# A change to a kernel

A Trainium2 kernel in raw Bass. Each change is traced through the code before it is run; then its result is given, and at the end why.

## The inputs

From the reference program:

~~~python
kernel_name = 'mk_conv_seq_d2_conv_nchw256_7ca1c2'
~~~

The reference program's inputs, by name, type and shape:

~~~text
x: float32 [4, 256, 64, 64]
L0_conv_w1: float32 [16, 256]
L0_conv_b1: float32 [16]
L1_conv_weights: float32 [256, 256, 3, 3]
L1_conv_gamma: float32 [256]
L1_conv_beta: float32 [256]
~~~

## The kernel

This version passes the check below. Parts that the changes do not touch are left out, as marked.

~~~python
from contextlib import ExitStack
import numpy as np
import concourse.bass as bass
from concourse import mybir
F32 = mybir.dt.float32
F32R = mybir.dt.float32r
BF16 = mybir.dt.bfloat16
I16 = mybir.dt.int16
ALU = mybir.AluOpType
ACT = mybir.ActivationFunctionType
AX = mybir.AxisListType
ds = bass.ds
NB, C, H, W = 4, 256, 64, 64
N = H * W
CT = C // 128
KF = 16
KE = 3 * KF
KS = KE + 2
S0 = 64
MT = N // 128
QC = 512
QT = QC // 128
CH = N // QC
NT = NB * CH
GM = 2
G = MT // GM
NG = NT * G
GW = GM * QC
SU = 2 * G
LAG = 24
RP = 3
SL = N // 512
FW = 512
FU = N // (2 * FW)
XP = 6
XB = 3
XG = MT // 4
DEN = 10.0
EPS = 1e-5
TAPS = 9
PW = W + 2
UR = 16
UN = H // UR
UP = UR // 2
VK = 4
VLEN = VK * CT * UP * PW
PADLEN = CT * (UR + 2) * PW
def v_view(t):
    return t[:, 0:VLEN].rearrange("p (k c r w) -> p k c r w", k=VK, c=CT, w=PW)
def pad_view(t):
    return t[:, 0:PADLEN // 2].bitcast(BF16).rearrange("p (c r w) -> p c r w", c=CT, w=PW)
def load_x2(sp, x2d, b, to, sems):
    view = x2d.rearrange("(b t p n) -> b t p n", t=CT, p=128, n=N)
    per = UR * W
    for k in range(UN):
        for c in range(CT):
            sp.dma_start(to[:, c, k * per:(k + 1) * per], view[b, c, :, k * per:(k + 1) * per]
                         ).then_inc(sems[k], 16)
def sign_unit(nc, act, b, u, r, r_in, due, pads, signed, tiles=range(CT)):
    lo, hi = max(u * UR - 1, 0), min((u + 1) * UR + 1, H)
    for k in range(lo // UR, (hi - 1) // UR + 1):
        act.wait_ge(r_in[k], due)
    row = lo - (u * UR - 1)
    for c in tiles:
        nc.scalar.activation(pads[u % 2][:, c, row:row + hi - lo, 1:1 + W],
                             r[:, c, lo * W:hi * W].rearrange("p (h w) -> p h w", w=W),
                             ACT.Sign).then_inc(signed, 1)
def transform_unit(nc, pad, v, v_done):
    d = [pad[:, :, k:k + 2 * UP - 1:2, :] for k in range(4)]
    nc.gpsimd.tensor_tensor(v[:, 0], d[0], d[2], ALU.subtract)
    nc.gpsimd.tensor_tensor(v[:, 1], d[1], d[2], ALU.add)
    nc.gpsimd.tensor_tensor(v[:, 2], d[2], d[1], ALU.subtract)
    nc.gpsimd.tensor_tensor(v[:, 3], d[1], d[3], ALU.subtract).then_inc(v_done, 1)
def attention(nc, x, xt, w1r, cols, wn, wt, rd, x2d, T0, shared):
    xn, An, Bn, fw, tab, wk, al, sems = shared
    w_in, w_signed, wk_done, al_done, r0_in, pad_zero, signed, v_done, x2_stored = sems
    pads = [pad_view(fw), pad_view(tab)]
    V = [v_view(An), v_view(Bn)]
    sw = [xn[:, c, TAPS * C:TAPS * C * 3 // 2].bitcast(BF16).rearrange("p (t o) -> p t o", o=C) for c in range(CT)]
    with ExitStack() as ctx:
        def sb(name, shape, dt):
            return ctx.enter_context(nc.sbuf_tensor(name, shape, dt))
        def ps(name, shape, dt=F32):
            return ctx.enter_context(nc.psum_tensor(name, shape, dt))
        def sem(name):
            return ctx.enter_context(nc.semaphore(name))
        T = [T0, sb("T1", [128, N], F32R)]
        U = [sb(f"U{k}", [128, QC], F32R) for k in range(2)]
        xh = sb("xh", [128, MT, C], F32R)
        xl = sb("xl", [128, MT, C], F32R)
        P = sb("P", [128, 2, GW], F32)
# ... lines 92 to 95 left out
        R = sb("R", [128, QC], F32)
# ... lines 97 to 149 left out
        r_in = sem("r_in")
# ... lines 151 to 167 left out
        PA = G * (NT - 1)
        UH = LAG - 2
        def unit_count(v):
            return v + 1 - UH if v >= 2 * UH else v // 2 + 1
        def unit_at(v):
            t, w = divmod(v, SU)
            pair, half = divmod(w, 2)
            j, i = divmod(pair, QT)
            return t, 2 * j + half, i
        HEAD_F = {0: (0, 1, 2), 4: (3,)}
        HEAD_HL = {0: (0, 1), 2: (2,), 4: (3,)}
        steps = [divmod(n, G) for n in range(-LAG, NG)]
        xb = x.rearrange("(b t p n) -> b p t n", t=CT, p=128, n=N)
        def projected(t, g):
            b, q = divmod(t, CH)
            if t >= 0 and b < NB - 1 and 1 <= q <= FU and g == 5:
                return (b + 1) * FU + q - 1
            return None
        def part_groups(t):
            if t == NT - 1:
                return (1, 2, 3, 4, 5, 6)
            if t % CH == 0:
                return (2, 5, 8, 11, 12, 13)
            if t % CH == CH - 1:
                return (1, 2, 3, 6, 9, 12)
            return (1, 3, 5, 7, 12, 13)
        def split_at(t, g):
            b, q = divmod(t, CH)
            if t < 0 or q not in (0, CH - 1):
                return None
            n = g + (G if q == 0 else 0) - 3
            nxt = b if q == 0 else b + 1
            if n % 3 == 2 or not 0 <= n // 3 < XG or not 0 < nxt < NB:
                return None
            return 2 * (nxt * XG + n // 3) + n % 3
        block = ctx.enter_context(nc.Block())
        @block.sync
        def _(sp):
            def load_piece(s):
                if s >= XP:
                    sp.wait_ge(f_filled, 2 * ((s - XP) // 2 + 1))
                b, sl = divmod(s, SL)
                sp.dma_start(xp[s % XP], xb[b, :, :, sl * 512:(sl + 1) * 512]).then_inc(xp_in[s % XP], 16)
            def load_xt(m):
                if m >= XB:
                    sp.wait_ge(xl_done, 2 * (m - XB + 1))
                at = m * (4 * 128 * C)
                sp.dma_start(landed[m % XB].rearrange("p k c -> p (k c)"),
                             xt[at:at + 4 * 128 * C].rearrange("(p n) -> p n", p=128)).then_inc(xt_in[m % XB], 16)
            def load_res(t):
                b, q = divmod(t, CH)
                if t >= 2:
                    sp.wait_ge(x2_stored, 16 * (t - 1))
                sp.dma_start(xres[:, t % 2], xb[b, :, :, q * QC:(q + 1) * QC]).then_inc(xres_in[t % 2], 16)
            def f_rows(s):
                b, k = divmod(s, FU)
                if b >= 2:
                    sp.wait_ge(e_done, (b - 1) * CH * G)
                sp.wait_ge(hl_done, s + 1)
                for base, landed_in in ((S0, ts_in), (0, te_in)):
                    for j in range(2):
                        at = (2 * k + j) * 512
                        sp.dma_start(T[b % 2][base:base + KS, at:at + 512].bitcast(F32),
                                     hl[s % 2][j * S0:j * S0 + KS, :]).then_inc(landed_in[s % 2], 16)
            def scan_rows(t):
# ... lines 233 to 245 left out
                for to, at in ((0, 0), (1, 2), (2, 1)):
                    sp.dma_start(U[t % 2][S0 + to * KF:S0 + (to + 1) * KF, :].bitcast(F32),
                                 src[row + at * KF:row + (at + 1) * KF, s]).then_inc(us_in[t % 2], 16)
            def energy_rows(t):
                sp.wait_ge(us_in[t % 2], 48 * (t // 2 + 1))
                if t >= 2:
                    sp.wait_ge(e_done, G * (t - 1))
                sp.dma_start(U[t % 2][0:KE, :].bitcast(F32), U[t % 2][S0:S0 + KE, :].bitcast(F32)).then_inc(ue_in[t % 2], 16)
            def shift_rows(t):
                sp.wait_ge(row_done, t + 1)
                for j in range(4):
                    sp.dma_start(U[t % 2][KE:KS, :].bitcast(F32).rearrange("k (i c) -> k i c", i=QT)[
                        :, :, j * 32:(j + 1) * 32], rows_t[j * 32:j * 32 + 2 * QT, :]).then_inc(row_in, 16)
                if t >= 1:
                    sp.wait_ge(r_in, 16 * t)
                for j in range(4):
                    sp.dma_start(rd.rearrange("(i c) -> i c", i=QT)[:, j * 32:(j + 1) * 32],
                                 rows_t[j * 32 + 2 * QT:j * 32 + 3 * QT, :]).then_inc(rd_out, 16)
            def load_r(t):
                sp.wait_ge(rd_out, 64 * (t + 1))
                if t >= 1:
                    sp.wait_ge(top_done, CT * t)
                    sp.wait_ge(scaled, CT * t)
                sp.dma_start(R[:], rd.rearrange("(o n) -> o n", o=1).to_broadcast([128, QC])).then_inc(r_in, 16)
            def store_x2(t):
                b, q = divmod(t, CH)
                sp.wait_ge(x2_done, CT * (t + 1))
                sp.dma_start(x2d.rearrange("(b t p n) -> b p t n", t=CT, p=128, n=N)[b, :, :, q * QC:(q + 1) * QC],
                             xres[:, t % 2]).then_inc(x2_stored, 16)
            sp.dma_start(w1s, w1r.rearrange("(t p) k -> p t k", p=128)).then_inc(w1_in, 16)
            load_piece(0)
# ... lines 277 to 336 left out
            def project(s, bank):
                for k in range(2 * s, 2 * s + 2):
                    pe.wait_ge(xp_in[k % XP], 16 * (k // XP + 1))
                for c in range(CT):
                    for j in range(2):
                        mm = pe.matmul(bank[j * S0:(j + 1) * S0, 0:512], w1s[:, c, :], xp[(2 * s + j) % XP][:, c, :],
                                       start=c == 0, stop=c == CT - 1)
                        if c == CT - 1:
                            mm.then_inc(f_filled, 1)
            def energy(e, k):
                t, g = divmod(e, G)
                b = t // CH
                m = g * GM + k
                return pe.matmul(ee[:, k * QC:(k + 1) * QC], T[b % 2][0:KS, m * 128:(m + 1) * 128],
                                 U[t % 2][0:KS, :], start=True, stop=True)
            def scan(v):
                t, j, i = unit_at(v)
                if v // 2 >= UH + 1:
                    pe.wait_ge(bsum_done, unit_count(v - 2))
                elif v % 2 == 0:
                    pe.wait_ge(bsum_done, (UH - 1) // 3 * 3 + 1)
                pe.matmul(sc[v % 2], U[t % 2][S0:S0 + KE, i * 128:(i + 1) * 128],
                          T[t // CH % 2][S0:S0 + KE, j * 512:(j + 1) * 512], start=True, stop=True).then_inc(s_done, 1)
            def scan_wide(u):
                t, j, i = unit_at(2 * u)
                if u >= 3:
                    pe.wait_ge(bsum_done, u - 2)
                for k in range(2):
                    mm = pe.matmul(wide[u % 3][:, k * 512:(k + 1) * 512],
                                   U[t % 2][S0:S0 + KE, i * 128:(i + 1) * 128],
                                   T[t // CH % 2][S0:S0 + KE, (j + k) * 512:(j + k + 1) * 512], start=True, stop=True)
                mm.then_inc(s_done, 1)
            def attend(t, g, c, i, half):
                k, w, p = ((0, xh, Ph), (0, xl, Ph), (1, xh, Ph), (1, xl, Ph), (0, xh, Pl), (1, xh, Pl))[i]
                s = (t * G + g) % RP
                rows = slice(half * 64, (half + 1) * 64)
                to = (acc_t, acc_b)[half][c]
                return pe.matmul(to[:, :], w[rows, g * GM + k, c * 128:(c + 1) * 128], p[rows, s, k * QC:(k + 1) * QC],
                                 start=g == 0 and i == 0, stop=g == G - 1 and i == 5)
# ... lines 376 to 446 left out
        def _(act):
            def exps(e):
                act.wait_ge(e_done, e + 1)
                if e >= 2:
                    act.wait_ge(pl_done, e - 1)
                mm = nc.scalar.activation(P[:, e % 2, :], ee[:], ACT.Exp)
                if e < PA:
                    mm.then_inc(p_done, 1)
                else:
                    act.wait_ge(av_done, 2 * (e - RP + 1))
                    nc.scalar.activation(Ph[:, e % RP, :], ee[:], ACT.Exp).then_inc(p_done, 1)
            def block_sum(v, to):
                t, j, i = unit_at(v)
                w = j * QT + i
                act.wait_ge(nmax_done, unit_count(v))
                nc.scalar.activation(to, to, ACT.Exp, bias=nb[:, t % 2, w:w + 1],
                                     accum_out=bsum[:, t % 2, w:w + 1]).then_inc(bsum_done, 1)
            def copy_bottom(t, c):
                if c == 0:
                    act.wait_ge(acc_done, 2 * (t + 1))
                else:
                    act.wait_ge(av_done, 2 * G * (t + 1))
                if t > 0:
                    act.wait_ge(x2_done, CT * (t - 1) + c + 1)
                nc.scalar.copy(tb[:, c, :], acc_b[c][:]).then_inc(bot_done, 1)
            def copy_f(s, bank):
                act.wait_ge(f_filled, 2 * (s + 1))
                if s >= 2:
                    act.wait_ge(hl_done, s - 1)
                nc.scalar.activation(Fp[s % 2][0:S0 + KS, :], bank[0:S0 + KS, 0:512], ACT.Identity,
                                     bias=col[0:S0 + KS, 0:1]).then_inc(fp_done, 1)
            act.wait_ge(fill_done, 1)
            nc.scalar.activation(dd[:, 0:1], sr[:, 31:32], ACT.Exp)
            act.wait_ge(col_in, 16)
            for t, g in steps:
                n = t * G + g
# ... lines 483 to 497 left out
                if g == 8 and 0 <= t + 1 < NT:
                    act.wait_ge(dd_done, t + 2)
                    nc.scalar.activation(wg[:], dd[:], ACT.Exp).then_inc(wg_done, 1)
                if projected(t, g) is not None:
                    copy_f(projected(t, g), ee)
                h = split_at(t, g)
                if h is not None:
                    m, p = divmod(h, 2)
                    b, k = divmod(h, 2 * XG)
                    act.wait_ge(xt_in[m % XB], 16 * (m // XB + 1))
                    act.wait_ge(av_done, 2 * ((b * CH - 1) * G + k + 1))
                    nc.scalar.copy(xh[:, 2 * k:2 * k + 2, :], landed[m % XB][:, 2 * p:2 * p + 2, :]).then_inc(xh_done, 1)
                if t == NT - 2 and g in (8, 10):
                    c = g // 2 - 4
                    act.wait_ge(w_in, 16 * CT)
                    nc.scalar.activation(sw[c].rearrange("p t o -> p (t o)"), xn[:, c, 0:TAPS * C],
                                         ACT.Sign).then_inc(w_signed, 1)
                if t == NT - 1 and 7 <= g < 11:
                    k, c = divmod(g - 7, CT)
                    act.wait_ge(pad_zero, 2)
                    sign_unit(nc, act, 0, k, xn, r0_in, 32, pads, signed, (c,))
        @block.vector
        def _(dve):
            def split_f(s):
                dve.wait_ge(fp_done, s + 1)
                rows = slice(0, S0 + KS)
                nc.vector.tensor_copy(f1[s % 2][rows, :].bitcast(F32R), Fp[s % 2][rows, :]).then_inc(f1_done, 1)
                dve.wait_ge(f1_done, s + 1)
                if s >= 2:
# ... lines 527 to 531 left out
                nc.vector.scalar_tensor_tensor(hl[s % 2][rows, :].bitcast(F32R), f1[s % 2][rows, :], col[rows, 1:2],
                                               Fp[s % 2][rows, :], ALU.mult, ALU.add).then_inc(hl_done, 1)
            def block_max(v, of):
                t, j, i = unit_at(v)
                w = j * QT + i
                dve.wait_ge(s_done, unit_count(v))
                nc.vector.tensor_reduce(nb[:, t % 2, w:w + 1], of, AX.X, ALU.max,
                                        negate=True).then_inc(nmax_done, 1)
            def lower(e):
                if e < PA:
                    dve.wait_ge(ph_done, e + 1)
                else:
                    dve.wait_ge(p_done, e + 1)
                if e >= RP:
                    dve.wait_ge(av_done, 2 * (e - RP + 1))
                nc.vector.tensor_tensor(Pl[:, e % RP, :], P[:, e % 2, :], Ph[:, e % RP, :].bitcast(F32),
                                        ALU.subtract).then_inc(pl_done, 1)
            def scale_top(t, c):
                dve.wait_ge(r_in, 16 * (t + 1))
                if c == 0:
                    dve.wait_ge(acc_done, 2 * (t + 1))
                else:
                    dve.wait_ge(av_done, 2 * G * (t + 1))
                if t > 0:
                    dve.wait_ge(joined, CT * (t - 1) + c + 1)
                nc.vector.tensor_tensor(tc[:, c, :], acc_t[c][:], R[:], ALU.mult).then_inc(top_done, 1)
            def finish(c):
                t = NT - 1
                d = CT * t + c
                scale_top(t, c)
                dve.wait_ge(x2_done, d)
                nc.vector.tensor_tensor(tb[:, c, :], acc_b[c][:, :], R[:], ALU.mult).then_inc(scaled, 1)
                dve.wait_ge(scaled, d + 1)
                dve.wait_ge(top_done, d + 1)
                nc.vector.tensor_tensor(tb[:, c, :], tb[:, c, :], tc[:, c, :], ALU.add).then_inc(joined, 1)
                dve.wait_ge(joined, d + 1)
                dve.wait_ge(xres_in[t % 2], 16 * (t // 2 + 1))
                nc.vector.tensor_tensor(xres[:, t % 2, c, :], tb[:, c, :], xres[:, t % 2, c, :],
                                        ALU.add).then_inc(x2_done, 1)
            def row_max(t):
                dve.wait_ge(nmax_done, unit_count(SU * (t + 1) - 1))
# ... lines 573 to 578 left out
                nc.vector.tensor_tensor(dd[:].rearrange("p (j i) -> p j i", i=QT),
                                        negm[:].rearrange("p (o i) -> p o i", o=1).to_broadcast([128, SL, QT]),
                                        nb[:, t % 2, :].rearrange("p (j i) -> p j i", i=QT),
                                        ALU.subtract).then_inc(dd_done, 1)
            def row_weights(t):
                dve.wait_ge(wg_done, t + 1)
# ... lines 585 to 592 left out
            def row_sum(t):
                dve.wait_ge(wd_done, t + 1)
                nc.vector.tensor_reduce(den[:], wd[:].rearrange("p (j i) -> p i j", i=QT), AX.X,
                                        ALU.add).then_inc(den_done, 1)
                dve.wait_ge(den_done, t + 1)
                nc.vector.reciprocal(sr[:, 2 * QT:3 * QT], den[:]).then_inc(stat_done, 1)
                dve.wait_ge(stat_done, t + 1)
                if t > 0:
                    dve.wait_ge(row_in, 64 * t)
                    dve.wait_ge(rd_out, 64 * t)
                nc.vector.transpose(rows_t[:], sr[:]).then_inc(row_done, 1)
            def make_weights(c, part):
                rows = [sw[c][:, 3 * k:3 * k + 3, :] for k in range(3)]
                if part == 0:
                    dve.wait_ge(w_signed, c + 1)
                    dve.wait_ge(xl_done, 2 * NB * XG)
                    nc.vector.tensor_copy(wk[:, c, 0, :, :], rows[0])
                    nc.vector.tensor_copy(wk[:, c, 3, :, :], rows[2])
                    nc.vector.tensor_tensor(wk[:, c, 1, :, :], rows[0], rows[2], ALU.add).then_inc(outer_done, 1)
                if part == 1:
                    dve.wait_ge(outer_done, c + 1)
                    nc.vector.tensor_tensor(wk[:, c, 2, :, :], wk[:, c, 1, :, :], rows[1],
                                            ALU.subtract).then_inc(inner_done, 1)
                if part == 2:
                    dve.wait_ge(inner_done, c + 1)
# ... lines 618 to 657 left out
        @block.gpsimd
        def _(pool):
            nc.gpsimd.memset(sr[:], 0.0).then_inc(fill_done, 1)
            nc.gpsimd.memset(nb[:], 1e30).then_inc(fill_done, 1)
            nc.gpsimd.memset(bsum[:], 0.0).then_inc(fill_done, 1)
            def lower_x(h):
                m, p = divmod(h, 2)
                k = h % (2 * XG)
                tiles = slice(2 * k, 2 * k + 2)
                if m < XG:
                    pool.wait_ge(xt_in[m % XB], 16 * (m // XB + 1))
                    nc.gpsimd.tensor_copy(xh[:, tiles, :], landed[m % XB][:, 2 * p:2 * p + 2, :]).then_inc(xh_done, 1)
                pool.wait_ge(xh_done, h + 1)
                nc.gpsimd.tensor_tensor(xl[:, tiles, :], landed[m % XB][:, 2 * p:2 * p + 2, :],
                                        xh[:, tiles, :].bitcast(F32), ALU.subtract).then_inc(xl_done, 1)
            def round_p(e):
                pool.wait_ge(p_done, e + 1)
                if e >= RP:
                    pool.wait_ge(av_done, 2 * (e - RP + 1))
                nc.gpsimd.tensor_copy(Ph[:, e % RP, :], P[:, e % 2, :]).then_inc(ph_done, 1)
            def scale_bottom(t, c):
                pool.wait_ge(r_in, 16 * (t + 1))
                pool.wait_ge(bot_done, CT * t + c + 1)
                nc.gpsimd.tensor_tensor(tb[:, c, :], tb[:, c, :], R[:], ALU.mult).then_inc(scaled, 1)
            def join(t, c):
                pool.wait_ge(scaled, CT * t + c + 1)
                pool.wait_ge(top_done, CT * t + c + 1)
                nc.gpsimd.tensor_tensor(tb[:, c, :], tb[:, c, :], tc[:, c, :], ALU.add).then_inc(joined, 1)
            def add_x(t, c):
                pool.wait_ge(joined, CT * t + c + 1)
                pool.wait_ge(xres_in[t % 2], 16 * (t // 2 + 1))
                nc.gpsimd.tensor_tensor(xres[:, t % 2, c, :], tb[:, c, :], xres[:, t % 2, c, :],
                                        ALU.add).then_inc(x2_done, 1)
            for h in range(2 * XG):
                lower_x(h)
            for t, g in steps:
                n = t * G + g
                e = n + 2
                if 0 <= e < PA:
                    round_p(e)
                part = None
                if t >= 1 and g in part_groups(t):
                    part = part_groups(t).index(g)
                if part in (0, 1):
                    scale_bottom(t - 1, part)
                if part in (2, 4):
                    join(t - 1, part // 4)
                if part in (3, 5):
                    add_x(t - 1, part // 5)
                h = split_at(*divmod(n - 1, G))
                if h is not None:
                    lower_x(h)
                if t == NT - 2 and g == 4:
                    pool.wait_ge(f_filled, 2 * NB * FU)
                    for k in range(2):
                        nc.gpsimd.memset((fw, tab)[k][:], 0.0).then_inc(pad_zero, 1)
                if t == NT - 1 and g in (9, 12):
                    k = g // 3 - 3
                    pool.wait_ge(signed, CT * (k + 1))
                    transform_unit(nc, pads[k], V[k], v_done)
def convolution(nc, gb, x2d, out, shared):
    SLOT = (0, 1, 2, 0)
    LAST = (1, 2, 3, 0)
    PIECE = UR * W
    xn, An, Bn, fw, tab, wk, al, sems = shared
    w_in, w_signed, wk_done, al_done, r0_in, pad_zero, signed, v_done, x2_stored = sems
    pads = [pad_view(fw), pad_view(tab)]
    V = [v_view(An), v_view(Bn)]
    wk_flat = wk[:, :, :, :, :].rearrange("p c k x o -> p (c k x o)")
    homes = [fw[:, 0:PIECE], tab[:, 0:PIECE]] + [
        t[:, m * 2 * PIECE:(m + 1) * 2 * PIECE].bitcast(F32) for t in (An, Bn, wk_flat) for m in range(2)]
    with ExitStack() as ctx:
        def sb(name, shape, dt):
            return ctx.enter_context(nc.sbuf_tensor(name, shape, dt))
        def sem(name):
            return ctx.enter_context(nc.semaphore(name))
        xr = [xn, sb("xr1", [128, CT, N], F32), sb("xr2", [128, CT, N], F32)]
        Y = sb("Y", [128, CT, NB * N], I16)
        m1 = sb("m1", [128, CT, UP * W], I16)
        plus = sb("plus", [128, UP * W], I16)
        minus = sb("minus", [128, UP * W], I16)
        none = sb("none", [128, CT, 1, PW], BF16)
        g2 = sb("g2", [128, 4], F32)
        st = sb("st", [128, CT, NB * UN * 2, 6], F32)
        mv = sb("mv", [128, CT, 2], F32)
        sm = sb("sm", [128, 12, CT], F32)
        eps = sb("eps", [128, 1], F32)
        pm = [[ctx.enter_context(nc.psum_tensor(f"pm{o}_{k}", [128, UP * W], F32)) for k in range(VK)]
              for o in range(CT)]
        g_in = sem("g_in")
        r_in = [r0_in] + [[sem(f"r_in{slot}_{k}") for k in range(UN)] for slot in (1, 2)]
        m_filled = sem("conv_filled")
        m1_done = sem("m1_done")
        half_done = sem("half_done")
        y_done = sem("y_done")
        edge_done = sem("edge_done")
        none_done = sem("none_done")
        stats_done = sem("stats_done")
        step = sem("step")
        aggregated = sem("aggregated")
        root_in = sem("root_in")
        root_done = sem("root_done")
        coef_done = sem("coef_done")
        home_in = sem("home_in")
        shift_added = sem("shift_added")
        r_done = sem("r_done")
        stored = sem("stored")
        block = ctx.enter_context(nc.Block())
        SM = (lambda k: sm[:, k, :])
        def pieces():
            for b in LAST:
                for c in range(CT):
                    for k in range(UN):
                        yield b, c, k, (xr[SLOT[b]][:, c, k * PIECE:(k + 1) * PIECE] if b else homes[c * UN + k])
        ORDER = (1, 2, 0, 3)
        @block.sync
        def _(sp):
            sp.dma_start(g2[:], gb).then_inc(g_in, 16)
            load_x2(sp, x2d, 1, xr[1], r_in[1])
            load_x2(sp, x2d, 2, xr[2], r_in[2])
            sp.wait_ge(signed, CT * UN)
            sp.wait_ge(x2_stored, 16 * NT)
            load_x2(sp, x2d, 3, xr[0], r_in[0])
            view = x2d.rearrange("(b t p n) -> b t p n", t=CT, p=128, n=N)
            for h, home in enumerate(homes):
                c, k = divmod(h, UN)
                if h == 0:
                    sp.wait_ge(v_done, NB * UN)
                if h == 2:
                    sp.wait_ge(m_filled, (NB * UN - 1) * CT * VK)
                if h == 4:
                    sp.wait_ge(m_filled, NB * UN * CT * VK)
                sp.dma_start(home, view[0, c, :, k * PIECE:(k + 1) * PIECE]).then_inc(home_in, 16)
            for n, (b, c, k, r) in enumerate(pieces()):
                sp.wait_ge(r_done, n + 1)
                sp.dma_start(out[b, c * 128:(c + 1) * 128, k * PIECE:(k + 1) * PIECE], r).then_inc(stored, 16)
            n = NB * CT * UN
            sp.wait_ge(stored, 16 * n)
        @block.gpsimd
        def _(pool):
            nc.gpsimd.memset(none[:], 0.0).then_inc(none_done, 1)
            pool.wait_ge(none_done, 1)
            def unit(U, u, edges):
                pool.wait_ge(m_filled, (U - 1) * (VK * CT))
                if u == 0:
                    nc.gpsimd.tensor_tensor(pads[0][:, :, 0:1, :], none[:], none[:], ALU.add).then_inc(edge_done, 1)
                    pool.wait_ge(edge_done, edges)
                if u == UN - 1:
                    nc.gpsimd.tensor_tensor(pads[1][:, :, UR + 1:UR + 2, :], none[:], none[:],
                                            ALU.add).then_inc(edge_done, 1)
                    pool.wait_ge(edge_done, edges)
                pool.wait_ge(signed, U * CT + CT)
                transform_unit(nc, pads[u % 2], V[u % 2], v_done)
            unit(2, 2, 0)
            unit(3, 3, 1)
            with pool.Fori(1, NB) as b:
                for u in range(UN):
                    unit(b * UN + u, u, b * 2 + (0 if u == 0 else 1))
        @block.scalar
        def _(act):
            for U in range(NB * UN):
                if U + 2 < NB * UN:
                    b, u = divmod(U + 2, UN)
                    act.wait_ge(v_done, U + 1)
                    sign_unit(nc, act, b, u, xr[SLOT[b]], r_in[SLOT[b]], 64 if b == 3 else 32, pads, signed)
                for o in range(CT):
                    n = U * CT + o
                    act.wait_ge(m_filled, VK * n + 1)
                    nc.scalar.copy(m1[:, o, :], pm[o][1][:]).then_inc(m1_done, 1)
            act.wait_ge(root_in, 1)
            nc.scalar.activation(SM(3), SM(2), ACT.Sqrt, bias=eps[:]).then_inc(root_done, 1)
            act.wait_ge(coef_done, 2)
            for b, c, k, r in pieces():
                if b:
                    act.wait_ge(r_in[SLOT[b]][k], 64 if b == 3 else 32)
                else:
                    act.wait_ge(home_in, 16 * len(homes))
                nc.scalar.activation(r, r, ACT.Identity, bias=sm[:, 9, c:c + 1]).then_inc(shift_added, 1)
        @block.tensor
        def _(pe):
            pe.wait_ge(wk_done, 1)
            with pe.Fori(0, NB * UN // 2) as h:
                for u in range(2):
                    pe.wait_ge(v_done, h * 2 + (u + 1))
                    for o in range(CT):
                        pe.wait_ge(y_done, h * (2 * CT) + (u * CT + o + 1))
                        for k in ORDER:
                            for c in range(CT):
                                for dx in range(3):
                                    mm = pe.matmul(pm[o][k][:], wk[:, c, k, dx, o * 128:(o + 1) * 128],
                                                   V[u][:, k, c, :, dx:dx + W],
                                                   start=c == 0 and dx == 0, stop=c == CT - 1 and dx == 2)
                            mm.then_inc(m_filled, 1)
        @block.vector
        def _(dve):
            nc.vector.memset(eps[:], EPS).then_inc(y_done, 2)
            dve.wait_ge(al_done, CT)
            dve.wait_ge(g_in, 16)
            count = [0]
            def then(ins):
                count[0] += 1
                ins.then_inc(step, 1)
                dve.wait_ge(step, count[0])
            then(nc.vector.tensor_scalar(SM(0), al[:], 1.0 / (C * TAPS), None, ALU.mult))
            then(nc.vector.tensor_tensor(SM(1), SM(0), SM(0), ALU.mult))
            then(nc.vector.tensor_tensor(SM(5), SM(0), g2[:, 0:2], ALU.mult))
            with dve.Fori(0, NB * UN // 2) as h:
                for u in range(2):
                    for o in range(CT):
                        n = u * CT + o
                        y = Y[:, o, ds(h * (2 * PIECE) + u * PIECE, PIECE)]
                        rows = y.rearrange("p (r two w) -> p r two w", two=2, w=W)
                        dve.wait_ge(m1_done, h * (2 * CT) + (n + 1))
                        dve.wait_ge(m_filled, h * (2 * CT * VK) + (n * VK + 2))
                        nc.vector.tensor_tensor(plus[:], pm[o][2][:], m1[:, o, :], ALU.add).then_inc(half_done, 1)
                        nc.vector.tensor_tensor(minus[:], m1[:, o, :], pm[o][2][:],
                                                ALU.subtract).then_inc(half_done, 1)
                        dve.wait_ge(half_done, h * (4 * CT) + (2 * n + 2))
                        dve.wait_ge(m_filled, h * (2 * CT * VK) + (n * VK + 3))
                        nc.vector.scalar_tensor_tensor(
                            rows[:, :, 0, :], plus[:].rearrange("p (r w) -> p r w", w=W), 0.5,
                            pm[o][0][:].rearrange("p (r w) -> p r w", w=W), ALU.mult, ALU.add)
                        dve.wait_ge(m_filled, h * (2 * CT * VK) + (n * VK + 4))
                        nc.vector.scalar_tensor_tensor(
                            rows[:, :, 1, :], minus[:].rearrange("p (r w) -> p r w", w=W), 0.5,
                            pm[o][3][:].rearrange("p (r w) -> p r w", w=W), ALU.mult, ALU.subtract
                        ).then_inc(y_done, 1)
                        dve.wait_ge(y_done, h * (2 * CT) + (n + 3))
                        for k in range(2):
                            nc.vector.bn_stats(st[:, o, ds(h * 4 + (u * 2 + k), 1), :].rearrange("p a s -> p (a s)"),
                                               Y[:, o, ds(h * (2 * PIECE) + (u * PIECE + k * 512), 512)]
                                               ).then_inc(stats_done, 1)
            dve.wait_ge(stats_done, NB * UN * CT * 2)
            for c in range(CT):
                nc.vector.bn_aggr(mv[:, c, :], st[:, c, :, :].rearrange("p a s -> p (a s)")).then_inc(aggregated, 1)
            dve.wait_ge(aggregated, CT)
            nc.vector.tensor_tensor(SM(2), SM(1), mv[:, :, 1], ALU.mult).then_inc(root_in, 1)
            dve.wait_ge(root_done, 1)
            then(nc.vector.reciprocal(SM(4), SM(3)))
            then(nc.vector.tensor_tensor(SM(7), SM(5), SM(4), ALU.mult))
            then(nc.vector.tensor_tensor(SM(8), SM(7), mv[:, :, 0], ALU.mult))
            nc.vector.tensor_tensor(SM(9), g2[:, 2:4], SM(8), ALU.subtract).then_inc(coef_done, 2)
            for n, (b, c, k, r) in enumerate(pieces()):
                dve.wait_ge(shift_added, n + 1)
                nc.vector.scalar_tensor_tensor(r, Y[:, c, b * N + k * PIECE:b * N + (k + 1) * PIECE],
                                               sm[:, 7, c:c + 1], r, ALU.mult, ALU.add).then_inc(r_done, 1)
def build(nc, x, xt, w1r, cols, wn, wt, gb, rd, x2d, out):
    with ExitStack() as ctx:
        def sb(name, shape, dt):
            return ctx.enter_context(nc.sbuf_tensor(name, shape, dt))
        def sem(name):
            return ctx.enter_context(nc.semaphore(name))
        with nc.sbuf_tensor("T0", [128, N], F32R) as T0:
            pass
        xn = sb("xn", [128, CT, N], F32)
        An = sb("An", [128, VLEN], BF16)
        Bn = sb("Bn", [128, VLEN], BF16)
        fw = sb("fw", [128, PADLEN // 2], F32)
        tab = sb("tab", [128, PADLEN // 2], F32)
        wk = sb("wk", [128, CT, VK, 3, C], BF16)
        al = sb("al", [128, CT], F32)
        sems = (sem("w_in"), sem("w_signed"), sem("wk_done"), sem("al_done"),
                [sem(f"r_in0_{k}") for k in range(UN)], sem("pad_zero"), sem("signed"), sem("v_done"),
                sem("x2_stored"))
        shared = (xn, An, Bn, fw, tab, wk, al, sems)
        attention(nc, x, xt, w1r, cols, wn, wt, rd, x2d, T0, shared)
        convolution(nc, gb, x2d, out, shared)
def kernel(x, L0_conv_w1, L0_conv_b1, L1_conv_weights, L1_conv_gamma, L1_conv_beta):
# ... lines 926 to 948 left out
    args = [nc.dram_tensor(n, a.shape, F32, kind="ExternalInput").ap() for n, a in arrays.items()]
    args.append(nc.dram_tensor("rd", (QC,), F32, kind="Internal").ap())
    args.append(nc.dram_tensor("x2", (NB * C * N,), F32, kind="Internal").ap())
    args.append(nc.dram_tensor("out", (NB, C, N), F32, kind="ExternalOutput").ap())
# ... lines 953 to 955 left out
~~~

## The check

Each version is built for the chip and then run in the instruction-level simulator with its race detector on. The run must end, and the outputs must be finite and agree with the reference within bounds. A version can fail by a data race, a semaphore race, a deadlock, NaN or inf, wrong values, a read of memory that it has not written, or a refusal by the build. The simulator fills memory that was never written with NaN and refuses most reads of bytes that still belong to an earlier tile.

## Change 1, to the kernel above

~~~diff
--- before.py
+++ after.py
@@ -45,6 +45,7 @@
 VK = 4
 VLEN = VK * CT * UP * PW
 PADLEN = CT * (UR + 2) * PW
+YX = VLEN - 3 * UR * W
 def v_view(t):
     return t[:, 0:VLEN].rearrange("p (k c r w) -> p k c r w", k=VK, c=CT, w=PW)
 def pad_view(t):
@@ -717,28 +718,30 @@
                     transform_unit(nc, pads[k], V[k], v_done)
 def convolution(nc, gb, x2d, out, shared):
     SLOT = (0, 1, 2, 0)
-    LAST = (1, 2, 3, 0)
     PIECE = UR * W
+    NU = NB * UN
     xn, An, Bn, fw, tab, wk, al, sems = shared
     w_in, w_signed, wk_done, al_done, r0_in, pad_zero, signed, v_done, x2_stored = sems
     pads = [pad_view(fw), pad_view(tab)]
-    V = [v_view(An), v_view(Bn)]
     wk_flat = wk[:, :, :, :, :].rearrange("p c k x o -> p (c k x o)")
     homes = [fw[:, 0:PIECE], tab[:, 0:PIECE]] + [
-        t[:, m * 2 * PIECE:(m + 1) * 2 * PIECE].bitcast(F32) for t in (An, Bn, wk_flat) for m in range(2)]
+        t[:, m * 2 * PIECE:(m + 1) * 2 * PIECE].bitcast(F32) for t in (Bn, An, wk_flat) for m in range(2)]
     with ExitStack() as ctx:
         def sb(name, shape, dt):
             return ctx.enter_context(nc.sbuf_tensor(name, shape, dt))
         def sem(name):
             return ctx.enter_context(nc.semaphore(name))
         xr = [xn, sb("xr1", [128, CT, N], F32), sb("xr2", [128, CT, N], F32)]
-        Y = sb("Y", [128, CT, NB * N], I16)
+        Yv = sb("Yv", [128, CT * NB * N + YX], I16)
+        Y = [Yv[:, o * NB * N:(o + 1) * NB * N] for o in range(CT)]
+        late = CT * NB * N - 3 * PIECE
+        V = [v_view(An), v_view(Bn), v_view(Yv[:, late:late + VLEN].bitcast(BF16))]
         m1 = sb("m1", [128, CT, UP * W], I16)
         plus = sb("plus", [128, UP * W], I16)
         minus = sb("minus", [128, UP * W], I16)
         none = sb("none", [128, CT, 1, PW], BF16)
         g2 = sb("g2", [128, 4], F32)
-        st = sb("st", [128, CT, NB * UN * 2, 6], F32)
+        st = sb("st", [128, CT, NU * 2, 6], F32)
         mv = sb("mv", [128, CT, 2], F32)
         sm = sb("sm", [128, 12, CT], F32)
         eps = sb("eps", [128, 1], F32)
@@ -753,23 +756,33 @@
         edge_done = sem("edge_done")
         none_done = sem("none_done")
         stats_done = sem("stats_done")
+        eps_done = sem("eps_done")
         step = sem("step")
         aggregated = sem("aggregated")
         root_in = sem("root_in")
         root_done = sem("root_done")
         coef_done = sem("coef_done")
-        home_in = sem("home_in")
+        home_in = [sem(f"home_in{h}") for h in range(2 * UN)]
         shift_added = sem("shift_added")
-        r_done = sem("r_done")
+        r_dve = sem("r_dve")
+        r_pool = sem("r_pool")
         stored = sem("stored")
         block = ctx.enter_context(nc.Block())
-        SM = (lambda k: sm[:, k, :])
-        def pieces():
-            for b in LAST:
-                for c in range(CT):
-                    for k in range(UN):
-                        yield b, c, k, (xr[SLOT[b]][:, c, k * PIECE:(k + 1) * PIECE] if b else homes[c * UN + k])
+        SM = (lambda k, c: sm[:, k, c:c + 1])
+        places = [(U, o) for U in range(NU - 3) for o in range(CT)]
+        places += [(NU - 3, 0), (NU - 2, 0), (NU - 1, 0), (NU - 2, 1), (NU - 3, 1), (NU - 1, 1)]
+        NP = len(places)
+        LAST0 = NP - 4
         ORDER = (1, 2, 0, 3)
+        pieces = []
+        for c in range(CT):
+            for b in (1, 2, 3, 0):
+                for k in range(UN):
+                    r = xr[SLOT[b]][:, c, k * PIECE:(k + 1) * PIECE] if b else homes[c * UN + k]
+                    pieces.append((b, c, k, r))
+        EARLY = 7
+        by_pool = [n in (0, 2, 3, 5, 6) or n >= EARLY and n % 3 == 0 for n in range(len(pieces))]
+        nth = [sum(by_pool[:n + 1]) if by_pool[n] else n + 1 - sum(by_pool[:n + 1]) for n in range(len(pieces))]
         @block.sync
         def _(sp):
             sp.dma_start(g2[:], gb).then_inc(g_in, 16)
@@ -779,128 +792,163 @@
             sp.wait_ge(x2_stored, 16 * NT)
             load_x2(sp, x2d, 3, xr[0], r_in[0])
             view = x2d.rearrange("(b t p n) -> b t p n", t=CT, p=128, n=N)
-            for h, home in enumerate(homes):
+            def load_home(h):
                 c, k = divmod(h, UN)
-                if h == 0:
-                    sp.wait_ge(v_done, NB * UN)
-                if h == 2:
-                    sp.wait_ge(m_filled, (NB * UN - 1) * CT * VK)
-                if h == 4:
-                    sp.wait_ge(m_filled, NB * UN * CT * VK)
-                sp.dma_start(home, view[0, c, :, k * PIECE:(k + 1) * PIECE]).then_inc(home_in, 16)
-            for n, (b, c, k, r) in enumerate(pieces()):
-                sp.wait_ge(r_done, n + 1)
+                sp.dma_start(homes[h], view[0, c, :, k * PIECE:(k + 1) * PIECE]).then_inc(home_in[h], 16)
+            sp.wait_ge(v_done, NU)
+            load_home(0)
+            load_home(1)
+            for n, (b, c, k, r) in enumerate(pieces):
+                if n == 4:
+                    sp.wait_ge(m_filled, (NP - 1) * VK)
+                    load_home(2)
+                    load_home(3)
+                if n == 7:
+                    sp.wait_ge(m_filled, NP * VK)
+                    for h in range(4, 2 * UN):
+                        load_home(h)
+                sp.wait_ge(r_pool if by_pool[n] else r_dve, nth[n])
                 sp.dma_start(out[b, c * 128:(c + 1) * 128, k * PIECE:(k + 1) * PIECE], r).then_inc(stored, 16)
-            n = NB * CT * UN
-            sp.wait_ge(stored, 16 * n)
+            sp.wait_ge(stored, 16 * len(pieces))
         @block.gpsimd
         def _(pool):
             nc.gpsimd.memset(none[:], 0.0).then_inc(none_done, 1)
             pool.wait_ge(none_done, 1)
-            def unit(U, u, edges):
-                pool.wait_ge(m_filled, (U - 1) * (VK * CT))
+            edges = 0
+            for U in range(2, NU):
+                u = U % UN
+                if U >= 3:
+                    pool.wait_ge(m_filled, (U - 2) * (VK * CT))
                 if u == 0:
                     nc.gpsimd.tensor_tensor(pads[0][:, :, 0:1, :], none[:], none[:], ALU.add).then_inc(edge_done, 1)
+                    edges += 1
                     pool.wait_ge(edge_done, edges)
                 if u == UN - 1:
                     nc.gpsimd.tensor_tensor(pads[1][:, :, UR + 1:UR + 2, :], none[:], none[:],
                                             ALU.add).then_inc(edge_done, 1)
+                    edges += 1
                     pool.wait_ge(edge_done, edges)
                 pool.wait_ge(signed, U * CT + CT)
-                transform_unit(nc, pads[u % 2], V[u % 2], v_done)
-            unit(2, 2, 0)
-            unit(3, 3, 1)
-            with pool.Fori(1, NB) as b:
-                for u in range(UN):
-                    unit(b * UN + u, u, b * 2 + (0 if u == 0 else 1))
+                transform_unit(nc, pads[u % 2], V[U % 3], v_done)
+            for n, (b, c, k, r) in enumerate(pieces):
+                if by_pool[n]:
+                    pool.wait_ge(shift_added, n + 1)
+                    nc.gpsimd.scalar_tensor_tensor(r, Y[c][:, b * N + k * PIECE:b * N + (k + 1) * PIECE],
+                                                   SM(7, c), r, ALU.mult, ALU.add).then_inc(r_pool, 1)
         @block.scalar
         def _(act):
-            for U in range(NB * UN):
-                if U + 2 < NB * UN:
-                    b, u = divmod(U + 2, UN)
-                    act.wait_ge(v_done, U + 1)
-                    sign_unit(nc, act, b, u, xr[SLOT[b]], r_in[SLOT[b]], 64 if b == 3 else 32, pads, signed)
-                for o in range(CT):
-                    n = U * CT + o
-                    act.wait_ge(m_filled, VK * n + 1)
-                    nc.scalar.copy(m1[:, o, :], pm[o][1][:]).then_inc(m1_done, 1)
-            act.wait_ge(root_in, 1)
-            nc.scalar.activation(SM(3), SM(2), ACT.Sqrt, bias=eps[:]).then_inc(root_done, 1)
-            act.wait_ge(coef_done, 2)
-            for b, c, k, r in pieces():
+            def copy_m(i):
+                act.wait_ge(m_filled, VK * i + 1)
+                if i >= 2:
+                    act.wait_ge(half_done, 2 * (i - 1))
+                nc.scalar.copy(m1[:, i % 2, :], pm[i % 2][1][:]).then_inc(m1_done, 1)
+            def root(c):
+                act.wait_ge(root_in, c + 1)
+                nc.scalar.activation(SM(3, c), SM(2, c), ACT.Sqrt, bias=eps[:]).then_inc(root_done, 1)
+            def add_shift(n):
+                b, c, k, r = pieces[n]
+                act.wait_ge(coef_done, c + 1)
                 if b:
                     act.wait_ge(r_in[SLOT[b]][k], 64 if b == 3 else 32)
                 else:
-                    act.wait_ge(home_in, 16 * len(homes))
-                nc.scalar.activation(r, r, ACT.Identity, bias=sm[:, 9, c:c + 1]).then_inc(shift_added, 1)
+                    act.wait_ge(home_in[c * UN + k], 16)
+                nc.scalar.activation(r, r, ACT.Identity, bias=SM(9, c)).then_inc(shift_added, 1)
+            for i, (U, o) in enumerate(places):
+                S = i // CT + 2
+                if i % CT == 0 and S < NU:
+                    b, u = divmod(S, UN)
+                    act.wait_ge(v_done, S - 1)
+                    sign_unit(nc, act, b, u, xr[SLOT[b]], r_in[SLOT[b]], 64 if b == 3 else 32, pads, signed)
+                copy_m(i)
+                if i == LAST0 + 1:
+                    root(0)
+                    for n in range(3):
+                        add_shift(n)
+                if i == LAST0 + 2:
+                    for n in range(3, 6):
+                        add_shift(n)
+                if i == LAST0 + 3:
+                    for n in range(6, 9):
+                        add_shift(n)
+            root(1)
+            for n in range(9, len(pieces)):
+                add_shift(n)
         @block.tensor
         def _(pe):
             pe.wait_ge(wk_done, 1)
-            with pe.Fori(0, NB * UN // 2) as h:
-                for u in range(2):
-                    pe.wait_ge(v_done, h * 2 + (u + 1))
-                    for o in range(CT):
-                        pe.wait_ge(y_done, h * (2 * CT) + (u * CT + o + 1))
-                        for k in ORDER:
-                            for c in range(CT):
-                                for dx in range(3):
-                                    mm = pe.matmul(pm[o][k][:], wk[:, c, k, dx, o * 128:(o + 1) * 128],
-                                                   V[u][:, k, c, :, dx:dx + W],
-                                                   start=c == 0 and dx == 0, stop=c == CT - 1 and dx == 2)
-                            mm.then_inc(m_filled, 1)
+            for i, (U, o) in enumerate(places):
+                pe.wait_ge(v_done, U + 1)
+                if i >= 2:
+                    pe.wait_ge(y_done, i - 1)
+                for k in ORDER:
+                    for c in range(CT):
+                        for dx in range(3):
+                            mm = pe.matmul(pm[i % 2][k][:], wk[:, c, k, dx, o * 128:(o + 1) * 128],
+                                           V[U % 3][:, k, c, :, dx:dx + W],
+                                           start=c == 0 and dx == 0, stop=c == CT - 1 and dx == 2)
+                    mm.then_inc(m_filled, 1)
         @block.vector
         def _(dve):
-            nc.vector.memset(eps[:], EPS).then_inc(y_done, 2)
+            nc.vector.memset(eps[:], EPS).then_inc(eps_done, 1)
             dve.wait_ge(al_done, CT)
             dve.wait_ge(g_in, 16)
+            dve.wait_ge(eps_done, 1)
             count = [0]
             def then(ins):
                 count[0] += 1
                 ins.then_inc(step, 1)
                 dve.wait_ge(step, count[0])
-            then(nc.vector.tensor_scalar(SM(0), al[:], 1.0 / (C * TAPS), None, ALU.mult))
-            then(nc.vector.tensor_tensor(SM(1), SM(0), SM(0), ALU.mult))
-            then(nc.vector.tensor_tensor(SM(5), SM(0), g2[:, 0:2], ALU.mult))
-            with dve.Fori(0, NB * UN // 2) as h:
-                for u in range(2):
-                    for o in range(CT):
-                        n = u * CT + o
-                        y = Y[:, o, ds(h * (2 * PIECE) + u * PIECE, PIECE)]
-                        rows = y.rearrange("p (r two w) -> p r two w", two=2, w=W)
-                        dve.wait_ge(m1_done, h * (2 * CT) + (n + 1))
-                        dve.wait_ge(m_filled, h * (2 * CT * VK) + (n * VK + 2))
-                        nc.vector.tensor_tensor(plus[:], pm[o][2][:], m1[:, o, :], ALU.add).then_inc(half_done, 1)
-                        nc.vector.tensor_tensor(minus[:], m1[:, o, :], pm[o][2][:],
-                                                ALU.subtract).then_inc(half_done, 1)
-                        dve.wait_ge(half_done, h * (4 * CT) + (2 * n + 2))
-                        dve.wait_ge(m_filled, h * (2 * CT * VK) + (n * VK + 3))
-                        nc.vector.scalar_tensor_tensor(
-                            rows[:, :, 0, :], plus[:].rearrange("p (r w) -> p r w", w=W), 0.5,
-                            pm[o][0][:].rearrange("p (r w) -> p r w", w=W), ALU.mult, ALU.add)
-                        dve.wait_ge(m_filled, h * (2 * CT * VK) + (n * VK + 4))
-                        nc.vector.scalar_tensor_tensor(
-                            rows[:, :, 1, :], minus[:].rearrange("p (r w) -> p r w", w=W), 0.5,
-                            pm[o][3][:].rearrange("p (r w) -> p r w", w=W), ALU.mult, ALU.subtract
-                        ).then_inc(y_done, 1)
-                        dve.wait_ge(y_done, h * (2 * CT) + (n + 3))
-                        for k in range(2):
-                            nc.vector.bn_stats(st[:, o, ds(h * 4 + (u * 2 + k), 1), :].rearrange("p a s -> p (a s)"),
-                                               Y[:, o, ds(h * (2 * PIECE) + (u * PIECE + k * 512), 512)]
-                                               ).then_inc(stats_done, 1)
-            dve.wait_ge(stats_done, NB * UN * CT * 2)
-            for c in range(CT):
+            then(nc.vector.tensor_scalar(sm[:, 0, :], al[:], 1.0 / (C * TAPS), None, ALU.mult))
+            then(nc.vector.tensor_tensor(sm[:, 1, :], sm[:, 0, :], sm[:, 0, :], ALU.mult))
+            then(nc.vector.tensor_tensor(sm[:, 5, :], sm[:, 0, :], g2[:, 0:2], ALU.mult))
+            def output(i):
+                U, o = places[i]
+                p = pm[i % 2]
+                rows = Y[o][:, U * PIECE:(U + 1) * PIECE].rearrange("p (r two w) -> p r two w", two=2, w=W)
+                dve.wait_ge(m1_done, i + 1)
+                dve.wait_ge(m_filled, i * VK + 2)
+                nc.vector.tensor_tensor(plus[:], p[2][:], m1[:, i % 2, :], ALU.add).then_inc(half_done, 1)
+                nc.vector.tensor_tensor(minus[:], m1[:, i % 2, :], p[2][:], ALU.subtract).then_inc(half_done, 1)
+                dve.wait_ge(half_done, 2 * i + 2)
+                dve.wait_ge(m_filled, i * VK + 3)
+                nc.vector.scalar_tensor_tensor(
+                    rows[:, :, 0, :], plus[:].rearrange("p (r w) -> p r w", w=W), 0.5,
+                    p[0][:].rearrange("p (r w) -> p r w", w=W), ALU.mult, ALU.add)
+                dve.wait_ge(m_filled, i * VK + 4)
+                nc.vector.scalar_tensor_tensor(
+                    rows[:, :, 1, :], minus[:].rearrange("p (r w) -> p r w", w=W), 0.5,
+                    p[3][:].rearrange("p (r w) -> p r w", w=W), ALU.mult, ALU.subtract).then_inc(y_done, 1)
+                dve.wait_ge(y_done, i + 1)
+                for k in range(2):
+                    at = U * PIECE + k * 512
+                    nc.vector.bn_stats(st[:, o, U * 2 + k, :], Y[o][:, at:at + 512]).then_inc(stats_done, 1)
+            def coefficients(c, seen):
+                dve.wait_ge(stats_done, seen)
                 nc.vector.bn_aggr(mv[:, c, :], st[:, c, :, :].rearrange("p a s -> p (a s)")).then_inc(aggregated, 1)
-            dve.wait_ge(aggregated, CT)
-            nc.vector.tensor_tensor(SM(2), SM(1), mv[:, :, 1], ALU.mult).then_inc(root_in, 1)
-            dve.wait_ge(root_done, 1)
-            then(nc.vector.reciprocal(SM(4), SM(3)))
-            then(nc.vector.tensor_tensor(SM(7), SM(5), SM(4), ALU.mult))
-            then(nc.vector.tensor_tensor(SM(8), SM(7), mv[:, :, 0], ALU.mult))
-            nc.vector.tensor_tensor(SM(9), g2[:, 2:4], SM(8), ALU.subtract).then_inc(coef_done, 2)
-            for n, (b, c, k, r) in enumerate(pieces()):
-                dve.wait_ge(shift_added, n + 1)
-                nc.vector.scalar_tensor_tensor(r, Y[:, c, b * N + k * PIECE:b * N + (k + 1) * PIECE],
-                                               sm[:, 7, c:c + 1], r, ALU.mult, ALU.add).then_inc(r_done, 1)
+                dve.wait_ge(aggregated, c + 1)
+                nc.vector.tensor_tensor(SM(2, c), SM(1, c), mv[:, c, 1:2], ALU.mult).then_inc(root_in, 1)
+                dve.wait_ge(root_done, c + 1)
+                then(nc.vector.reciprocal(SM(4, c), SM(3, c)))
+                then(nc.vector.tensor_tensor(SM(7, c), SM(5, c), SM(4, c), ALU.mult))
+                then(nc.vector.tensor_tensor(SM(8, c), SM(7, c), mv[:, c, 0:1], ALU.mult))
+                nc.vector.tensor_tensor(SM(9, c), g2[:, 2 + c:3 + c], SM(8, c), ALU.subtract).then_inc(coef_done, 1)
+            def scale_add(n):
+                b, c, k, r = pieces[n]
+                if not by_pool[n]:
+                    dve.wait_ge(shift_added, n + 1)
+                    nc.vector.scalar_tensor_tensor(r, Y[c][:, b * N + k * PIECE:b * N + (k + 1) * PIECE],
+                                                   SM(7, c), r, ALU.mult, ALU.add).then_inc(r_dve, 1)
+            for i in range(NP):
+                output(i)
+                if i == LAST0:
+                    coefficients(0, 2 * (LAST0 + 1))
+                if i == LAST0 + 1:
+                    scale_add(1)
+                if i == LAST0 + 2:
+                    scale_add(4)
+            coefficients(1, 2 * NP)
+            for n in range(EARLY, len(pieces)):
+                scale_add(n)
 def build(nc, x, xt, w1r, cols, wn, wt, gb, rd, x2d, out):
     with ExitStack() as ctx:
         def sb(name, shape, dt):
~~~

### Trace

1. The diff in order.
 - `YX` is added, sizing a tail on `Yv`.
 - `homes` swaps An and Bn. `Yv` is flat I16, and `V` gains a third view at its tail.
 - Semaphores: eight `home_in`, `eps_done`, `r_dve` and `r_pool`. `SM` is per channel tile.
 - `places`, `pieces`, `by_pool` and `nth` set the new orders.
 - Sync: home loads are interleaved with stores.
 - Pool: unrolled units, an earlier `m_filled` wait, and a share of the final scale-add.
 - Scalar: `copy_m`, `root` and `add_shift`. Tensor and Vector are unrolled over `places`, with PSUM set `pm[i % 2]`.

2. Sizes. VLEN = 4·2·8·66 = 4224, and YX = 4224 − 3072 = 1152. `Yv` has 32768 + 1152 = 33920 elements. `late` = 29696, and `late + VLEN` = 33920, in bounds. Shared bytes per partition: 32768 + 2·8448 + 2·4752 + 12288 + 8 = 71464. Convolution: 65536 + 67840 + 2048 + 2048 + 264 + 16 + 1536 + 16 + 96 + 4 = 139404. The total is 210868 against about 212,800, so it fits before small alignment padding.

3. Places. Units 0..12 give i = 0..25, then (13,0)=26, (14,0)=27, (15,0)=28, (14,1)=29, (13,1)=30, (15,1)=31. NP = 32 and LAST0 = 28. The first trip uses pm[0], i=1 uses pm[1], and i=2 waits `y_done` ≥ 1, which is output(0). At i=31 the wait is 30, so output(29) has freed pm[1]. ScalarE's read precedes that through `m1_done`.

4. Does Y[1] overwrite V[2] while TensorE reads it? V[2] covers the columns of Y[1] units 13..15 plus the tail. Its last reader is unit 14, place 29. Output(29) writes V offsets 1024..2047 after `m_filled` ≥ 119, when k = 1, 2, 0 are done. The remaining k = 3 reads offsets 3168..4223, beyond the Y end at 3072. Outputs 30 and 31 come later. The even-row write is disjoint from the only live reads, so this closes.

5. V reuse by GpSimd. At U=3 the wait is 8, so unit 0 is consumed. At U=14 it is 96, so units 0..11 are done and V[2]'s former user 11 is free. At U=15 it is 104, so unit 12 is free. U=2 has no wait, and V[2] is then new memory inside this block. Its earlier owner is taken up in step 9.

6. Vector and Scalar chain. `copy_m(i)` waits `half_done` ≥ 2(i−1), covering the m1 slot reader output(i−2). `coefficients(0, 58)` follows outputs 0..28 and therefore all 16 units of o=0. `root(0)` follows `copy_m(29)`, which needs `m_filled` 117 and `half_done` 56, both reachable without the coefficients. `add_shift(0..2)` releases `scale_add(1)`. `copy_m(31)` needs output(29), which VectorE does before `scale_add(1)`. No cycle appears.

7. Homes and stores. Bn last serves unit 13 at place 30, and `m_filled` ≥ 124 covers it. An (unit 15) and wk wait for 128. Homes 0 and 1 wait `v_done` ≥ 16, the last pad read. Each home has its own semaphore, avoiding mixed DMA counts. `by_pool` selects 0, 2, 3, 5, 6 early and VectorE takes 1 and 4. `nth` counts within each engine's semaphore. The new GpSimd operands are all SBUF, with a [128,1] fp32 scalar; the Trainium skill does not say whether that fused form is refused there.

8. Pad edges. At U=7 GpSimd rewrites row 17 of pads[1]. The old wait of 48 implied that transform 5 had finished; the new wait of 40 implies only units 0 to 4. The signs of unit 6, already waited for, imply only `v_done` ≥ 5. So no semaphore confirms transform 5's read of row 17. Each partition is served by the same Q7 core, which takes its next instruction after its own share (the Trainium skill, GPSIMD engine reference), so the values are preserved. Whether a detector accepts this same-engine write after read is less certain.

9. Who owned V[2]'s bytes earlier? V[2] starts at 71464 + 65536 + 59392 = 196392 and ends at 204840. In attention, the printed tensors T1, U0, U1, xh, xl and P reach 165672. Ph and Pl, three slots of 1024 fp32 each, add 24576 to give 190248. R (2048), `xres` (8192), tb and tc (4096 each) also need homes. Lines 92–95 and 97–149 are left out, so the exact `xres` address cannot be read.

10. Can its range be bounded? `store_x2(30)` and `store_x2(31)` read `xres`. `load_res(31)` waits only 16·30, so both may be in flight at the end. The printed wait on all stores is `sp.wait_ge(x2_stored, 16 * NT)` in the convolution, after the loads of batches 1 and 2. In the passing version this wait reaches compute through the batch 3 load: sign unit 12 waits it in iteration U=10, before that iteration's m1 copies. Y[1] from unit 10 on is thus ordered: bytes 169768 + 20480 = 190248 up to 202536. Xr1, xr2, earlier Y and m1 onward are not ordered by it. An `xres` allocated right after Ph and Pl lies at 190248..198440, and after R at 192296..200488. Both sit in the ordered window, and both overlap V[2].

11. Is the new early write ordered with those DMA reads? At U=2 GpSimd has only `pool.wait_ge(signed, 6)`. ScalarE's sign of unit 2 waits `v_done` ≥ 1 and batch 0's `r0_in`, neither implying stores 30 and 31. Sync's end of block is not a completion of its DMAs: the Trainium skill (DMA page) gives the completion semaphore as the order an author has. Nothing printed orders this write after the stores. A final wait inside the hidden Sync lines could close it, though the later explicit wait would then be redundant.

12. Weighing. Arithmetic, PSUM reuse, the Y/V overlap and the counts close. The strongest fault is V[2] written by transform 2 over bytes that the last x2 stores may still be reading; the thinner pad-edge ordering is second and is also a race. The layout is inferred, so some doubt remains. The forecast is a data race, met early in the convolution.

Verdict before the run: it fails with a data race (chance of passing: 40 in 100).

### Result

The version was refused by the build.

~~~text
ValueError: I-29952: Engine Pool is invalid for TensorScalarPtr instruction. Must be DVE. A scalar_tensor_tensor runs only on the Vector engine (DVE), and the compiler refuses the program. Use nc.vector.scalar_tensor_tensor
  line 1001, in kernel: build(nc, *args)
  line 972, in build: convolution(nc, gb, x2d, out, shared)
  line 813, in convolution: @block.gpsimd
  line 836, in _: nc.gpsimd.scalar_tensor_tensor(r, Y[c][:, b * N + k * PIECE:b * N + (k + 1) * PIECE],
~~~

## Trying a fix

The message says that `scalar_tensor_tensor` lowers to TensorScalarPtr, which the Pool engine may not run. Change 1 set it off by giving GpSimd the pieces in `by_pool`, with `SM(7, c)` as pointer scalar; it is the only such call printed for GpSimd. A repair that keeps the GpSimd share can supply a GpSimd multiply and add in calls other than `scalar_tensor_tensor`. Two `tensor_tensor` calls do, the first with `SM(7, c)` broadcast. The product needs room. By step 2's total only about 1,900 bytes remain, but the 2304-byte tail of `Yv` is free once place 29 is read, at `m_filled` 120, and holds 512 fp32 values. So each piece goes in two halves, each step awaited, and Sync counts two per piece. The refusal came before any race check, so the orders missing at U=7 in step 8 and in step 11 get waits too.

~~~diff
--- before.py
+++ after.py
@@ -767,4 +767,5 @@
         r_dve = sem("r_dve")
         r_pool = sem("r_pool")
+        product_done = sem("product_done")
         stored = sem("stored")
         block = ctx.enter_context(nc.Block())
@@ -808,5 +809,5 @@
                     for h in range(4, 2 * UN):
                         load_home(h)
-                sp.wait_ge(r_pool if by_pool[n] else r_dve, nth[n])
+                sp.wait_ge(r_pool if by_pool[n] else r_dve, nth[n] * (2 if by_pool[n] else 1))
                 sp.dma_start(out[b, c * 128:(c + 1) * 128, k * PIECE:(k + 1) * PIECE], r).then_inc(stored, 16)
             sp.wait_ge(stored, 16 * len(pieces))
@@ -816,6 +817,8 @@
             pool.wait_ge(none_done, 1)
             edges = 0
+            pool.wait_ge(x2_stored, 16 * NT)
             for U in range(2, NU):
                 u = U % UN
+                pool.wait_ge(v_done, U - 1)
                 if U >= 3:
                     pool.wait_ge(m_filled, (U - 2) * (VK * CT))
@@ -831,9 +834,20 @@
                 pool.wait_ge(signed, U * CT + CT)
                 transform_unit(nc, pads[u % 2], V[U % 3], v_done)
+            half = PIECE // 2
+            product = Yv[:, CT * NB * N:CT * NB * N + PIECE].bitcast(F32)
+            pool.wait_ge(m_filled, (LAST0 + 2) * VK)
+            made = 0
             for n, (b, c, k, r) in enumerate(pieces):
                 if by_pool[n]:
                     pool.wait_ge(shift_added, n + 1)
-                    nc.gpsimd.scalar_tensor_tensor(r, Y[c][:, b * N + k * PIECE:b * N + (k + 1) * PIECE],
-                                                   SM(7, c), r, ALU.mult, ALU.add).then_inc(r_pool, 1)
+                    for q in range(2):
+                        at = b * N + k * PIECE + q * half
+                        part = r[:, q * half:(q + 1) * half]
+                        nc.gpsimd.tensor_tensor(product, Y[c][:, at:at + half],
+                                                SM(7, c).to_broadcast([128, half]), ALU.mult).then_inc(product_done, 1)
+                        made += 1
+                        pool.wait_ge(product_done, made)
+                        nc.gpsimd.tensor_tensor(part, product, part, ALU.add).then_inc(r_pool, 1)
+                        pool.wait_ge(r_pool, made)
         @block.scalar
         def _(act):
~~~

No GpSimd call with a pointer scalar remains. The tail is written only after place 29 has read `V[2]`, and each product is awaited before its add and each add before the next product. No SBUF is added. The waits on `x2_stored` and `v_done` need only work already issued, so no cycle appears. The risks are the int16 by fp32 product with a zero-step operand on GpSimd, and a fault in the left-out lines. A pass is more likely than not. Chance of passing: 72 in 100.

The patched version was refused by the build.

~~~text
DOES NOT COMPILE: (TensorTensor: I-29968)Source Kernel "kernel:"File "kernel.py",line 846 [INTERNAL_ERROR] [NCC_IBIR766] Instruction I-29968 (TensorTensor) cannot run on engine Pool: the Pool engine does not support a mixed int/float TensorTensor (in0=int16, in1=float32). This is an instruction-specific engine requirement. Please check if the opcode is allowed to run on this engine with this exact instruction configuration.
[cut]
~~~

### A second try, on top of the first

The first try removed the refused TensorScalarPtr: that message is gone, and a second build refusal that its own patch brought in now shows. The first patch fell short in dtype. Its multiply reads `Y[c]`, a slice of `Yv` allocated as I16, beside the fp32 `SM(7, c)`; the message names in0=int16 and in1=float32 and refuses that mix in a TensorTensor on Pool. The message is cut, with its reason complete. The add that follows has only fp32 operands, and `transform_unit` only BF16 ones, so no other printed GpSimd call mixes them. A repair that keeps this `tensor_tensor` can make the int16 values fp32 first. A `tensor_copy` from `Y[c]` into `product` does it in the same 512-element scratch, then the multiply runs in place, each step awaited.

~~~diff
--- before.py
+++ after.py
@@ -844,8 +844,10 @@
                         at = b * N + k * PIECE + q * half
                         part = r[:, q * half:(q + 1) * half]
-                        nc.gpsimd.tensor_tensor(product, Y[c][:, at:at + half],
-                                                SM(7, c).to_broadcast([128, half]), ALU.mult).then_inc(product_done, 1)
+                        nc.gpsimd.tensor_copy(product, Y[c][:, at:at + half]).then_inc(product_done, 1)
                         made += 1
-                        pool.wait_ge(product_done, made)
+                        pool.wait_ge(product_done, 2 * made - 1)
+                        nc.gpsimd.tensor_tensor(product, product, SM(7, c).to_broadcast([128, half]),
+                                                ALU.mult).then_inc(product_done, 1)
+                        pool.wait_ge(product_done, 2 * made)
                         nc.gpsimd.tensor_tensor(part, product, part, ALU.add).then_inc(r_pool, 1)
                         pool.wait_ge(r_pool, made)
~~~

Both `tensor_tensor` calls now take fp32 only, and the one dtype change sits in a copy. `product_done` rises by two per half, to 2·made − 1 after the copy and 2·made after the multiply; `r_pool` stays at two per piece, as Sync expects. An int16 value is exact in fp32, so the result keeps its bounds. The remaining risks are a refusal of the converting copy or of the broadcast, and a race that neither build reached. A pass is likely. Chance of passing: 74 in 100.

The patched version passed the check.

The run confirms that the check accepts a converting `tensor_copy` and two fp32 `tensor_tensor` calls on GpSimd; the patched version was not run on a chip. The patch cures the fault and keeps the GpSimd share, at six instructions a piece instead of one and a scratch that waits for place 29. The `x2_stored` wait rests on left-out lines for the address of `xres`. No run tested it or the `v_done` wait alone. The tries show one repair, and it applies only if GpSimd keeps its share. Issuing those calls through `nc.vector`, as the first message advises, would also answer the refusal, but would take that share back.

## Why change 1 failed

The rules come from the build's messages. The one that refused change 1 is that a `scalar_tensor_tensor` runs on VectorE alone. The other, that a `tensor_tensor` on GpSimd may not mix an integer input with a float one, refused only the first try. Before the change every printed `scalar_tensor_tensor` was issued through `nc.vector`, and `Y` was read by VectorE alone, so neither rule came into play on GpSimd. Shapes, semaphore counts and space play no part in either refusal.

On a chip. The build refuses this version, so no program exists and nothing reaches a chip.

The trace in hindsight. Step 7 checked the operands' memory and left the legality of the opcode on GpSimd open. Step 12 then never weighed it, though a build refusal comes before any race can be simulated. The printed code gave a warning: the change turns an `nc.vector.scalar_tensor_tensor` into an `nc.gpsimd` one, a form that no line of the passing kernel shows. That is a warning sign, not proof. The dtype of `Yv` was a warning for the replacement: the printed GpSimd arithmetic had no int16 input before the change.

The arithmetic of steps 2, 4, 9 and 10 recounts correctly. Step 10 is wrong to call all earlier Y unordered: in the passing version the same wait also orders `Y[0]` from unit 10 on, bytes 157480 to 169768, which does not touch its conclusion. Step 12's forecast of a data race was wrong for this run, and its statement that the pad edge is also a race is unproven. The race of steps 10 and 11 stays unproven: the address of `xres` is not printed, and no version without the added waits reached the simulator. The patched version orders that place with `pool.wait_ge(x2_stored, 16 * NT)` before U = 2, and the pad edge of step 8 with `pool.wait_ge(v_done, U - 1)`, which is 6 at U = 7. Its pass does not show whether either was needed.

To carry over. When work moves from VectorE to GpSimd, check each instruction's legality on that engine before its ordering: first a fused form with a per-partition scalar such as `scalar_tensor_tensor`, then the input dtypes of what replaces it. An open question of build legality has to be weighed ahead of any race.
